# A change to a kernel

A Trainium2 kernel in raw Bass. Each change is traced through the code before it is run; then its result is given, and at the end why.

## The inputs

From the reference program:

~~~python
kernel_name = 'mk_xattn_ffn_d2_seqx_r4_8f49d8'
~~~

The reference program's inputs, by name, type and shape:

~~~text
x: float32 [8, 256, 256]
ctx_768: float32 [8, 256, 192]
mask_BxS_bf1: bool [8, 256]
mask_BxS2_bf1: bool [8, 256]
L0_xattn_Wq: float32 [256, 128]
L0_xattn_Wk: float32 [192, 128]
L0_xattn_Wv: float32 [192, 256]
L0_xattn_W_film_in: float32 [256, 512]
L0_xattn_b_film_in: float32 [512]
L0_xattn_W_film_out: float32 [256, 512]
L0_xattn_b_film_out: float32 [512]
L0_xattn_g_norm_in: float32 [256]
L0_xattn_b_norm_in: float32 [256]
L0_xattn_g_norm_out: float32 [256]
L0_xattn_b_norm_out: float32 [256]
L0_xattn_g_ffn: float32 [256]
L0_xattn_b_ffn: float32 [256]
L0_xattn_W1: float32 [256, 1024]
L0_xattn_b1: float32 [1024]
L0_xattn_W2: float32 [1024, 256]
L0_xattn_b2: float32 [256]
L0_xattn_log_dt: float32 [256]
L0_xattn_A_re: float32 [256, 64]
L0_xattn_A_im: float32 [256, 64]
L0_xattn_C_re: float32 [256, 64]
L0_xattn_C_im: float32 [256, 64]
L0_xattn_D_skip: float32 [256]
L0_xattn_mod_gate: float32 []
L0_ffn_q_nw: float32 [255, 256]
L0_ffn_q_nb: float32 [255]
L0_ffn_q_w1: float32 [256, 256, 16]
L0_ffn_q_b1: float32 [256, 16]
L0_ffn_q_w2: float32 [256, 16, 256]
L0_ffn_q_b2: float32 [256, 256]
L0_ffn_k_nw: float32 [255, 256]
L0_ffn_k_nb: float32 [255]
L0_ffn_k_w1: float32 [256, 256, 16]
L0_ffn_k_b1: float32 [256, 16]
L0_ffn_k_w2: float32 [256, 16, 256]
L0_ffn_k_b2: float32 [256, 256]
L0_ffn_v_nw: float32 [255, 256]
L0_ffn_v_nb: float32 [255]
L0_ffn_v_w1: float32 [256, 256, 16]
L0_ffn_v_b1: float32 [256, 16]
L0_ffn_v_w2: float32 [256, 16, 256]
L0_ffn_v_b2: float32 [256, 256]
L0_ffn_f_nw: float32 [255, 256]
L0_ffn_f_nb: float32 [255]
L0_ffn_f_w1: float32 [256, 256, 16]
L0_ffn_f_b1: float32 [256, 16]
L0_ffn_f_w2: float32 [256, 16, 256]
L0_ffn_f_b2: float32 [256, 256]
L1_xattn_wq: float32 [256, 256]
L1_xattn_bq: float32 [256]
L1_xattn_wk: float32 [192, 256]
L1_xattn_bk: float32 [256]
L1_xattn_wv: float32 [192, 256]
L1_xattn_bv: float32 [256]
L1_xattn_wo: float32 [256, 256]
L1_xattn_bo: float32 [256]
L1_ffn_router_w: float32 [256, 8]
L1_ffn_router_bias: float32 []
L1_ffn_gate_w: float32 [8, 256, 128]
L1_ffn_up_w: float32 [8, 256, 128]
L1_ffn_down_w: float32 [8, 128, 256]
L1_ffn_s_gate_w: float32 [256, 512]
L1_ffn_s_up_w: float32 [256, 512]
L1_ffn_s_down_w: float32 [512, 256]
~~~

## The kernel

This version passes the check below. Parts that the changes do not touch are left out, as marked.

~~~python
from contextlib import ExitStack
import numpy as np
import concourse.bass as bass
from concourse import mybir
ALU = mybir.AluOpType
ACT = mybir.ActivationFunctionType
AX_X = mybir.AxisListType.X
F32 = mybir.dt.float32
BF16 = mybir.dt.bfloat16
I32 = mybir.dt.int32
U8 = mybir.dt.uint8
P = 128
B = 8
S = 256
# ... lines 15 to 17 left out
ST = S // P
# ... lines 19 to 25 left out
NEG_MASK = -1e30
# ... lines 27 to 29 left out
H1, DH1 = 16, 16
# ... lines 31 to 50 left out
def reached(eng, signal, i, k=None):
    eng.wait_ge(signal.s, i * signal.per + (signal.per if k is None else k))
# ... lines 53 to 60 left out
def in_turns(eng, step, count=B):
    with eng.Fori(0, count - 1) as i:
        step(i, i + 1)
    step(count - 1, None)
# ... lines 65 to 78 left out
    def wait(self, n=None):
# ... lines 80 to 105 left out
    def sb(self, ctx, name, shape, dt=F32, side="left"):
        return ctx.enter_context(self.nc.sbuf_tensor(name, shape, dt, side=side))
# ... lines 108 to 148 left out
        def sb(name, shape, dt=F32):
            return core.sb(ctx, "a_" + name, shape, dt)
# ... lines 151 to 197 left out
def first_stage(core, ctx, kr, ki, weights, leaves, tokens):
    nc, dram = core.nc, core.dram
    R = H0 * ST
    HALF = R // 2
    HD = D // 2
    with ExitStack() as own:
        def sb(name, shape, dt=F32):
            return core.sb(own, name, shape, dt)
# ... lines 206 to 244 left out
        top = sb("a_top", [P, R, TOPK])
# ... lines 246 to 257 left out
        sig = core.flag
        masks, bias_cast, bias_rest = (core.sem("a_" + n) for n in ("masks", "bias_cast",
                                                                    "bias_rest"))
        x_var, x_rs, xn_sb = sig("a_x_var"), sig("a_x_rstd"), sig("a_xn")
        xT_ps, xT_sb = sig("a_xT_ps"), sig("a_xT_sb")
        proj_ps, proj_sb = sig("a_proj_ps"), sig("a_proj_sb")
        v_ps, v_sb = sig("a_v_ps"), sig("a_v_sb")
        score_ps, score_sb = sig("a_score_ps"), sig("a_score_sb")
        first8, left, taken = sig("a_max"), sig("a_left"), sig("a_taken")
        exps, ranked, etop_sb = sig("a_exps"), sig("a_ranked"), sig("a_etop")
        shares, scaled, mean_sb = sig("a_shares"), sig("a_scaled", 2), sig("a_mean")
        at_ps, at_sb = sig("a_attnT_ps"), sig("a_attnT_sb")
        ct_ps, ct_sb = sig("a_ctT_ps"), sig("a_ctT_sb")
        fin_ps, fout_ps, fout_sb = sig("a_film_in_ps"), sig("a_film_out_ps", ST), sig("a_film_out", ST)
        x1_sb, spec_ps, spec_sb = sig("a_x1"), sig("a_spec_ps"), sig("a_spec")
        y_sb, y_ps, xt_pre, xt_sb = sig("a_y"), sig("a_y_ps"), sig("a_xt_pre"), sig("a_xt")
        h_var, h_rs, h_sb = sig("a_h_var"), sig("a_h_rstd"), sig("a_h")
        hT_ps, hT_sb = sig("a_hT_ps"), sig("a_hT_sb")
        up_ps, up_sb = sig("a_up_ps", HC), sig("a_up", HC)
        dn_ps, dn_sb = sig("a_down_ps"), sig("a_down")
        o_var, o_rs, o_sb, done = sig("a_o_var"), sig("a_o_rstd"), sig("a_o"), sig("a_done")
        n_var = sig("a_next_var")
# ... lines 280 to 282 left out
        scale = float(DH0) ** -0.5
# ... lines 284 to 287 left out
        with nc.Block() as block:
# ... lines 289 to 443 left out
            def _(act):
                def bias_first():
                    act.wait_ge(bias_rest, 1)
                    act.activation(parts[:], bias[:], ACT.Copy).then_inc(bias_cast, 1)
                def bias_second():
                    act.wait_ge(bias_rest, 2)
                    for r in (slice(32, 64), slice(64, 65)):
                        act.activation(parts[r], bias[r], ACT.Copy).then_inc(bias_cast, 1)
                def bias_third():
                    act.wait_ge(bias_rest, 3)
                    act.activation(parts[64:65], bias[64:65], ACT.Copy).then_inc(bias_cast, 1)
                def x_normal(f):
# ... lines 456 to 460 left out
                    for t in range(ST):
                        n = f * ST + t
                        last = act.activation(xn[f % SLOTS][:, t, :], core.x[:, n, :], ACT.Identity,
                                              bias=x_off[:, n:n + 1], scale=x_r1[:, n:n + 1])
# ... lines 465 to 471 left out
                def values_out(f):
                    reached(act, v_ps, f)
                    act.activation(v[f % SLOTS][:], pB[:], ACT.Copy).then_inc(v_sb.s, 1)
                def exponents(b):
                    reached(act, first8, b)
                    released(act, mean_sb, b)
                    for j in range(R):
                        last = act.activation(prob[:, j, :], score[:, j, :], ACT.Exp,
                                              bias=nmax[:, j:j + 1], scale=scale)
                    last.then_inc(exps.s, 1)
                def projected(f):
                    reached(act, xT_ps, f)
                    act.activation(xnT[:], pA[:], ACT.Copy).then_inc(xT_sb.s, 1)
                    reached(act, proj_ps, f)
                    released(act, score_ps, f)
                    act.activation(qk[:], pB[:], ACT.Copy).then_inc(proj_sb.s, 1)
                def top_exponents(b):
                    reached(act, ranked, b)
                    act.activation(etop[:], etop[:], ACT.Exp, scale=scale
                                   ).then_inc(etop_sb.s, 1)
                def scaled_shares(b):
                    reached(act, shares, b)
                    reached(act, exps, b)
                    for n in range(2):
                        for j in range(n * HALF, (n + 1) * HALF):
                            last = act.activation(prob[:, j, :], prob[:, j, :], ACT.Copy,
                                                  scale=einv[:, j:j + 1])
                        last.then_inc(scaled.s, 1)
                def scores_out(f):
                    reached(act, score_ps, f)
                    released(act, left, f)
                    released(act, exps, f)
                    act.activation(score[:].rearrange("p (h t) s -> p h t s", h=H0), pW[:],
                                   ACT.Copy).then_inc(score_sb.s, 1)
                def kernel_out(n):
                    act.wait_ge(kdone, n + 1)
                    for q in range(4):
                        act.activation(*k_part(n, q), ACT.Copy).then_inc(khalf, 1)
                def step(i):
                    m, b, f, e, z = i, i + 1, i + 2, i - 1, i - 2
                    if has(m):
                        reached(act, at_ps, m)
                        act.activation(attnT[:], pW[:, 2], ACT.Copy).then_inc(at_sb.s, 1)
                    if has(f):
                        values_out(f)
                    if has(m):
                        reached(act, ct_ps, m)
                        act.activation(ctT[:], pC[:], ACT.Copy).then_inc(ct_sb.s, 1)
                    if has(e):
                        reached(act, h_rs, e)
                        released(act, hT_ps, e)
                        for t in range(ST):
                            last = act.activation(h[:, t, :], xt[e % 2][:, t, :], ACT.Identity,
                                                  bias=off[:, 0, t:t + 1], scale=rstd[:, 0, t:t + 1])
                        last.then_inc(h_sb.s, 1)
                    if has(z):
                        reached(act, o_rs, z)
                        released(act, done, z)
                        for t in range(ST):
                            last = act.activation(out[:, t, :], xr[:, t, :], ACT.Identity,
                                                  bias=off[:, 1, t:t + 1], scale=rstd[:, 1, t:t + 1])
                        last.then_inc(o_sb.s, 1)
                    if has(e):
                        reached(act, hT_ps, e)
                        released(act, up_ps, e)
                        for c in range(DC):
                            last = act.activation(hT[:, c, :], pA[:, c, :], ACT.Identity,
                                                  bias=b_ffn[:, c:c + 1], scale=g_ffn[:, c:c + 1])
# ... lines 540 to 544 left out
                    if has(m):
                        released(act, xt_sb, m)
                        for t in range(ST):
                            reached(act, fout_ps, m, t + 1)
                            act.activation(f_out[:, t, :], (pB, pC)[t][:].rearrange(
                                "p a s -> p (a s)"), ACT.Copy).then_inc(fout_sb.s, 1)
                    if has(e):
                        gelus(e, range(HC // 2))
                    if has(m):
                        reached(act, spec_ps, m)
                        released(act, y_sb, m)
                        act.activation(spec[:], pW[:, 0:2].rearrange("p c k d -> p c (k d)"),
                                       ACT.Copy).then_inc(spec_sb.s, 1)
# ... lines 558 to 567 left out
                act.activation(em1[:], tmp[6][:], ACT.Tanh, scale=0.5).then_inc(given, 1)
                act.wait_ge(asked, 2)
                act.activation(s_half[:], bhalf[:], ACT.Sin).then_inc(given, 1)
                act.activation(s_quart[:], bhalf[:], ACT.Sin, scale=0.5).then_inc(given, 1)
                act.wait_ge(loaded, 16 * N_LOADS)
                act.wait_ge(picked, 1)
                act.activation(vmask[:], vmask8[:], ACT.Identity, bias=neg_mask[:, 0:1],
                               scale=-NEG_MASK).then_inc(masks, 1)
                act.activation(tmask[:], tmask8[:], ACT.Copy, scale=1.0 / H0).then_inc(masks, 1)
# ... lines 577 to 595 left out
                for t, ps in ((kr, pC), (ki, pH)):
                    act.activation(t[:], ps[:], ACT.Copy).then_inc(spectrum_in, 1)
# ... lines 598 to 600 left out
            def _(dve):
# ... lines 602 to 611 left out
                def eight(b, r):
                    if r == 0:
                        reached_apart(dve, score_sb, b)
                        released(dve, exps, b)
                    elif r == 1:
# ... lines 617 to 619 left out
                    for j in range(R):
                        do.mark(dve.max(top[:, j, 8 * r:8 * r + 8], row_in(r, j)))
                    if r == 0:
                        do.wait()
                        dve.tensor_scalar(nmax[:], top[:, :, 0], -scale, None, ALU.mult
                                          ).then_inc(first8.s, 1)
                def take(r, rows, signal=None):
                    do.wait_apart()
                    for j in rows:
                        last = dve.match_replace(rest[:, j, :], top[:, j, 8 * r:8 * r + 8],
# ... lines 630 to 634 left out
                def shares_of(b):
                    reached(dve, etop_sb, b)
                    do(dve.tensor_reduce(einv[:], etop[:], AX_X, ALU.add))
# ... lines 638 to 651 left out
                def step(i):
# ... lines 653 to 699 left out
                    if has(b):
# ... lines 701 to 706 left out
                        dve.tensor_tensor(etop[:], top[:], top[:, :, 0].unsqueeze(2)
# ... lines 708 to 724 left out
                def exp(out, x):
# ... lines 726 to 736 left out
                    do(dve.tensor_scalar(tint[:], n, 127.0, float(1 << 23), ALU.add, ALU.mult))
# ... lines 738 to 802 left out
                def powers(tr, ti, count, base, square_last=True):
                    br, bi = base
                    have, cur = 1, 0
                    while have < count:
# ... lines 807 to 814 left out
                        if have == count and not square_last:
# ... lines 816 to 857 left out
            def _(pe):
# ... lines 859 to 908 left out
                def scores(f):
# ... lines 910 to 952 left out
                def step(i):
# ... lines 954 to 1035 left out
                    if has(f):
                        if has(m):
                            reached(pe, spec_sb, m)
                        scores(f)
                    if has(m):
# ... lines 1041 to 1043 left out
                        elif has(e):
# ... lines 1045 to 1060 left out
                scores(0)
# ... lines 1062 to 1064 left out
                scores(1)
# ... lines 1066 to 1084 left out
    def __init__(self, core, ctx, name, kinds, tiles=ST, lasting=False):
        self.core, self.kinds, self.tiles = core, kinds, tiles
# ... lines 1087 to 1222 left out
        self.earlier = core.sb(ctx, f"earlier_groups{nf}", [P, nf, NT + 1, NG8], BF16)
class Routing:
# ... lines 1225 to 1227 left out
        self.core, self.tokens, self.leaves = core, tokens, leaves
        self.places, self.rows, self.leaf_i, self.nw, self.xnT = places, rows, leaf_i, nw, xnT
        def sb(n, shape, dt=F32):
            return core.sb(ctx, "r_" + n, shape, dt)
# ... lines 1232 to 1265 left out
    def act_turned(self, act, b):
        act.wait_ge(self.T_ps, b + 1)
        act.activation(self.xnT[:, b], self.psT, ACT.Copy).then_inc(self.T_sb, 1)
# ... lines 1269 to 1321 left out
        groups, earlier = self.places.groups, self.places.earlier
# ... lines 1323 to 1384 left out
        self.core, self.leaf_i, self.weights = core, leaf_i, weights
# ... lines 1386 to 1397 left out
def group_products(core, name, first, nf, leaves, weights, places, rows, beside, gelu=False,
# ... lines 1399 to 1402 left out
    with ExitStack() as own:
        def sb(n, shape, dt=F32):
            return core.sb(own, f"{name}_{n}", shape, dt)
# ... lines 1406 to 1476 left out
        with nc.Block() as block:
# ... lines 1478 to 1577 left out
            def _(act):
                def turned(f, t):
# ... lines 1580 to 1583 left out
                    act.activation(xT[:, :, t * P:(t + 1) * P],
                                   psX[n % 2][:, 0:(DC + 1) * P].rearrange("p (c k) -> p c k",
                                                                           k=P), ACT.Copy
                                   ).then_inc(x_sb, 1)
                def fetch(f, u, g):
# ... lines 1589 to 1594 left out
                    act.activation(w1[n % 3][:], weights.w1[:, :, bass.ds(g * P, P)], ACT.Copy
# ... lines 1596 to 1616 left out
                for n, (f, u) in enumerate(order):
# ... lines 1618 to 1624 left out
                    elif u + 3 >= UNITS and f + 1 < nf:
                        turned(f + 1, u + 3 - UNITS)
            @block.vector
            def _(dve):
# ... lines 1629 to 1643 left out
                def steps(f, k):
                    if k == 0:
# ... lines 1646 to 1649 left out
                        do(dve.scalar_tensor_tensor(reach[:], reach[:], float(NT - 1),
                                                    leaves.group_no[:], ALU.min, ALU.add))
                    else:
# ... lines 1653 to 1656 left out
                        do(dve.tensor_reduce(passed[:], below[:], AX_X, ALU.add))
                        dve.tensor_tensor(step[:, f:f + 1], passed[:, 1:2], passed[:, 0:1],
                                          ALU.subtract).then_inc(steps_at, 1)
                def slots(f, k):
# ... lines 1661 to 1668 left out
                    elif nf == 1:
                        do(dve.tensor_reduce(slot[:, f, :], at[:], AX_X, ALU.add))
                        do(dve.tensor_copy(core.back[:, f, :], slot[:, f, :]))
                    else:
                        do(dve.tensor_reduce(slot[:, f, :], at[:], AX_X, ALU.add))
# ... lines 1674 to 1702 left out
                def locate():
# ... lines 1704 to 1706 left out
                    do.mark(dve.scalar_tensor_tensor(place, tile, -float(P), slot[:, 0, :],
# ... lines 1708 to 1746 left out
                def add(f, u, g):
# ... lines 1748 to 1753 left out
                    elif u < NT:
# ... lines 1755 to 1813 left out
                for n, (f, u) in enumerate(order):
# ... lines 1815 to 1823 left out
                    elif f + 1 < nf and 0 <= u - SOON[f] < AHEAD:
# ... lines 1825 to 1828 left out
            def _(pe):
# ... lines 1830 to 1859 left out
                def count(f):
# ... lines 1861 to 1877 left out
                def words_of(f):
# ... lines 1879 to 1881 left out
                    elif route:
# ... lines 1883 to 1898 left out
                def rank_later(f, u):
# ... lines 1900 to 1903 left out
                    if u == 5:
                        count(2)
# ... lines 1906 to 1909 left out
                if route:
                    route.pe_turn(pe, 0)
                    for i in range(route.ITEMS + 2):
# ... lines 1913 to 1920 left out
                        if i == B + 3:
                            count(0)
# ... lines 1923 to 1925 left out
                        if i == 2 * B + 3:
                            count(1)
                        if i == 2 * B + 5:
                            rank(1)
                else:
                    count(0)
# ... lines 1932 to 1948 left out
                for n, (f, u) in enumerate(order):
                    if u + 3 < NT:
                        turn(f, u + 3)
                    elif u + 3 >= UNITS and f + 1 < nf:
# ... lines 1953 to 1959 left out
def token_attention(core, leaves, weights, places, rows, leaf_i):
    nc, dram = core.nc, core.dram
    MASKED, SLOTS4 = 127, 4
    with ExitStack() as own:
        def sb(n, shape, dt=F32):
            return core.sb(own, "t_" + n, shape, dt)
# ... lines 1966 to 1987 left out
        mchain, ychain, cchain = (core.sem("t_dve_" + n) for n in ("max", "y", "count"))
        PART = ST * 16
        with nc.Block() as block:
# ... lines 1991 to 2023 left out
            def _(act):
                def turned(b, n):
# ... lines 2026 to 2028 left out
                    act.activation(qkT[n][:], psQ[n][:], ACT.Copy).then_inc(qk_sb[n], 1)
                def weigh(b):
                    act.wait_ge(max_sb, b + 1)
                    for t in range(ST):
                        last = act.activation(p[:, t, :], psS[:, t, :], ACT.Exp,
                                              bias=nmx[:, t:t + 1], scale=float(D) ** -0.5,
                                              accum_out=total[b % 2][:, t:t + 1])
                    last.then_inc(p_sb, 1)
                def y_turned(b):
# ... lines 2038 to 2040 left out
                    act.activation(yT[:], psY[:], ACT.Copy).then_inc(yT_sb, 1)
# ... lines 2042 to 2059 left out
            def _(dve):
                def maximum(b):
# ... lines 2062 to 2065 left out
                    do(dve.tensor_reduce(mx[:], psS[:], AX_X, ALU.max))
                    dve.tensor_scalar(nmx[:], mx[:], -float(D) ** -0.5, None, ALU.mult
# ... lines 2068 to 2133 left out
            def _(pe):
# ... lines 2135 to 2146 left out
                def scores(b):
# ... lines 2148 to 2186 left out
                    if b:
                        pe.wait_ge(leaf_sb, b)
                    for h in range(2):
                        for c, k in enumerate((P, MASKED)):
                            last = pe.matmul(psF[:, h, :], leaves.path[0:k, c, h * P:(h + 1) * P],
                                             side[0:k, c, :], start=(c == 0), stop=(c == 1))
                    last.then_inc(f_ps, 1)
                def look_up(b):
                    pe.wait_ge(leaf_sb, b + 1)
                    if b:
                        pe.wait_ge(g_sb, b)
                    for t in range(ST):
                        for h in range(2):
                            last = pe.matmul(psG[:, t, :], leaf[:, h, t * P:(t + 1) * P],
                                             leaves.table[:, h, :], start=(h == 0), stop=(h == 1))
                    last.then_inc(g_ps, 1)
                for k in range(B + 3):
                    a, b, c, d = k, k - 1, k - 2, k - 3
                    if c == 0:
                        pe.wait_ge(loaded, 16 * 3)
                    if a < B:
                        turn(a, 0)
                    if 0 <= c < B:
                        turn_y(c)
                    if a < B:
                        turn(a, 1)
                    if 0 <= d < B:
                        look_up(d)
                    if 0 <= b < B:
                        turn_probs(b)
                    if 0 <= c < B:
                        logits(c)
                    if a < B:
                        scores(a)
                    if 0 <= b < B:
                        values(b)
                    if 0 <= c < B:
                        follow(c)
QC = H1 // 4
HALVES = 2
SUM_ROW = DH1
def past(eng, signal, count):
    if count > 0:
        eng.wait_ge(signal.s, count)
class SecondWeights:
    LOADS = 7 + H1
    def __init__(self, core, ctx):
        self.dram = core.dram
        def sb(n, shape):
            return core.sb(ctx, "c_" + n, shape, side="right")
        wq, wk = sb("wq", [P, DC, QC * P]), sb("wk", [CP, 2, QC * P])
        wv, wo = sb("wv", [CP, 2, D]), sb("wo", [P, DC, D])
        bq, bk = sb("bq", [P, QC]), sb("bk", [P, QC])
        bv, bo = sb("bv", [P, D]), sb("bo", [P, D])
        self.buffers = wq, wk, wv, wo, bq, bk, bv, bo
        self.loaded = core.lasting_sem("c_loaded")
    def load(self, sp):
        wq, wk, wv, wo, bq, bk, bv, bo = self.buffers
        dram = self.dram
        def load(out, in_):
            sp.dma_start(out, in_).then_inc(self.loaded, 16)
        load(wq[:], dram["c_wq"].rearrange("(c p) n -> p c n", p=P))
        load(wk[:], dram["c_wk"].rearrange("(c p) n -> p c n", p=CP))
        load(wv[:], dram["L1_xattn_wv"].rearrange("(c p) n -> p c n", p=CP))
        load(bq[:], dram["c_bq"])
        load(bk[:], dram["c_bk"])
        load(bv[:], dram["L1_xattn_bv"].partition_broadcast(P))
        load(bo[:], dram["L1_xattn_bo"].partition_broadcast(P))
        for h in range(H1):
            r = h % 8 * DH1
            load(wo[r:r + DH1, h // 8, :], dram["c_wo"][32 * h:32 * h + DH1, :])
def second_attention(core, weights, last, ahead, moe_front):
    nc, dram = core.nc, core.dram
    QK_SLOTS = 3
    with ExitStack() as own:
        def sb(n, shape, dt=F32):
            return core.sb(own, "c_" + n, shape, dt)
        wq, wk, wv, wo, bq, bk, bv, bo = weights.buffers
        loaded, N_LOADS = weights.loaded, weights.LOADS
        xn, xnT = sb("xn", [P, ST, D]), sb("xnT", [P, DC, S])
# ... lines 2267 to 2272 stand in the diff
        att, attnT = sb("att", [P, ST, D]), sb("attnT", [P, DC, S])
        norms = Norms(core, own, "c", 1)
        psA = core.ps(own, "c_psA", [P, 4, ST, S])
        psY = [core.ps(own, f"c_psY{n}", [P, 2, S]) for n in range(4)]
        ready, blank = core.sem("c_ready"), core.sem("c_blank")
        ahead_ps, ahead_sb = core.sem("c_first_chunk_ps"), core.sem("c_first_chunk_sb")
        x_in = [core.sem(f"c_x_in{b}") for b in range(B)]
        sig = core.flag
        bias_in, norm, done = (sig("c_" + n) for n in ("bias_in", "norm", "done"))
        xT_ps, xT_sb, v_ps, v_sb, at_ps, at_sb, f_ps = (
            sig("c_" + n) for n in ("xT_ps", "xT_sb", "v_ps", "v_sb", "at_ps", "at_sb", "f_ps"))
# ... lines 2284 to 2290 stand in the diff
        KEYS_AT, QUERIES_AT = (2, 2), (2, 3)
        SHIFTS_AT, SUMS_AT, TURNED_AT = (0, 1), (0, 3), (3, 0)
        def keys_at(b, n):
            return psY[0] if (b, n) == (0, 1) else psY[KEYS_AT[n]]
        with nc.Block() as block:
            @block.sync
            def _(sp):
                ahead.load(sp)
            @block.gpsimd
            def _(pool):
                def tiles(b):
                    return core.x[:, b * ST:(b + 1) * ST, :]
                def front(b):
                    for t in range(b * ST, (b + 1) * ST):
                        pool.indirect_dma_start(
                            core.x[:, t, :], None, core.sorted_y[3],
                            bass.IndirectOffsetOnAxis(core.back[:, 0, t:t + 1], 0),
                            compute_op=ALU.add).then_inc(x_in[b], 16)
                def front_root(b):
                    do = Chain(pool, pchain, b, 1)
                    reached(pool, norms.var, b)
                    rstd_of(pool, do, norms.rstd[:, 0, :], norms.mv[:, 0, :, 1], norms.half[:]
                            ).then_inc(norms.rs.s, 1)
                    do.end()
                def front_bias(b):
                    reached(pool, norm, b)
                    pool.tensor_tensor(tiles(b), tiles(b),
                                       bo[:].unsqueeze(1).to_broadcast([P, ST, D]),
                                       ALU.add).then_inc(bias_in.s, 1)
                pool.memset(norms.half[:], -0.5).then_inc(ready, 1)
                pool.wait_ge(last.added, 16 * NT)
                front(0)
                pool.wait_ge(ready, 1)
                front_root(0)
                front(1)
                pool.wait_ge(loaded, 16 * N_LOADS)
                for j in range(4):
                    pool.wait_ge(ready, 1 + j)
                    pool.affine_select(out=bk[:], in_=bk[:], compare_op=ALU.not_equal, fill=-1.0,
                                       base=-(32 * j + SUM_ROW), pattern=[[0, QC]],
                                       channel_multiplier=1).then_inc(ready, 1)
                front_bias(0)
                front_root(1)
                front_bias(1)
                for b in range(2, B):
                    front(b)
                    front_root(b)
                    front_bias(b)
                moe_front.set_half(pool)
                moe_front.root(pool, 0)
            @block.scalar
            def _(act):
                def turned_x(b):
                    reached(act, xT_ps, b)
                    act.activation(xnT[:], psY[1][:], ACT.Copy).then_inc(xT_sb.s, 1)
                def queries(b, n):
                    reached(act, q_ps, b, n + 1)
                    for c in range(2):
                        last = act.activation(qT[b % QK_SLOTS][:, 2 * n + c, :],
# ... lines 2350 to 2355 stand in the diff
                                   ).then_inc(exps.s, 1)
                def heads(b, n):
                    reached(act, o_ps, b, n + 1)
                    act.activation(attT[:, 2 * n:2 * n + 2, :], psY[SUMS_AT[n]][:], ACT.Copy
                                   ).then_inc(o_sb.s, 1)
                def turned_back(b):
                    reached(act, at_ps, b)
                    act.activation(attnT[:], psY[1][:], ACT.Copy).then_inc(at_sb.s, 1)
                def moe_turned():
                    act.wait_ge(ahead_ps, 1)
                    act.activation(moe_front.xnT[:, 0, :], psY[2][:].rearrange("p a s -> p (a s)"),
                                   ACT.Copy).then_inc(ahead_sb, 1)
                    reached(act, moe_front.t_ps, 0)
                    act.activation(moe_front.xnT[:, 1, :], psY[1][:].rearrange("p a s -> p (a s)"),
                                   ACT.Copy).then_inc(moe_front.t_sb.s, 1)
                act.wait_ge(loaded, 16 * N_LOADS)
                turned_x(0)
                queries(0, 0)
# ... lines 2374 to 2386 stand in the diff
                    if n < B:
                        turned_x(n)
                    if b < B:
# ... lines 2390 to 2395 stand in the diff
            @block.vector
            def _(dve):
                def rows_of(b):
                    return lambda t: core.x[:, b * ST + t, :]
                def statistics(b):
                    dve.wait_ge(x_in[b], 16 * ST)
                    if b:
                        reached(dve, norm, b - 1)
                    do = Chain(dve, nchain, b, ST)
                    for t in range(ST):
                        do.mark(dve.bn_stats(norms.st[:, t, :], rows_of(b)(t)))
                    do.wait()
                    for t in range(ST):
                        last = dve.bn_aggr(norms.mv[:, 0, t, :], norms.st[:, t, :])
                    last.then_inc(norms.var.s, 1)
                    do.end()
                def normalise(b):
                    if b:
                        reached(dve, xT_ps, b - 1)
                    norms.normal(dve, b, 0, xn, rows_of(b)).then_inc(norm.s, 1)
                def values(b):
                    reached(dve, v_ps, b)
                    heads_of = [t.rearrange("p t (h d) -> p t h d", h=H1) for t in (
                        psY[1][:], bv[:].unsqueeze(1).to_broadcast([P, ST, D]))]
                    dve.tensor_tensor(v[b % 2][:, :, :, 0:DH1], *heads_of, ALU.add
                                      ).then_inc(v_sb.s, 1)
                def keys(b, n):
                    reached(dve, k_ps, b, n + 1)
                    dve.tensor_tensor(kT[b % QK_SLOTS][:, 2 * n:2 * n + 2, :], keys_at(b, n)[:],
                                      bk[:, 2 * n:2 * n + 2].unsqueeze(2).to_broadcast([P, 2, S]),
# ... lines 2426 to 2433 stand in the diff
                    rows = qT[b % QK_SLOTS][:, 2 * n:2 * n + 2, :]
                    dve.tensor_tensor(rows, psY[SHIFTS_AT[n]][:], rows, ALU.add
                                      ).then_inc(m_sb.s, 1)
                def divided(b, n):
                    do = Chain(dve, dchain, HALVES * b + n, 1)
                    reached(dve, t_ps, b, n + 1)
                    o = psY[TURNED_AT[n]][:].rearrange("p t (h d) -> p t h d", d=32)
                    do(dve.reciprocal(total[:, n], o[:, :, :, SUM_ROW]))
                    dve.tensor_tensor(
                        att[:, :, n * P:(n + 1) * P].rearrange("p t (h d) -> p t h d", d=DH1),
                        o[:, :, :, 0:DH1],
                        total[:, n].unsqueeze(3).to_broadcast([P, ST, H1 // 2, DH1]),
                        ALU.mult).then_inc(t_sb.s, 1)
                    do.end()
                def finish(b):
                    reached(dve, f_ps, b)
                    reached(dve, bias_in, b)
                    x_i = core.x[:, b * ST:(b + 1) * ST, :]
                    dve.tensor_tensor(x_i, psY[2][:], x_i, ALU.add).then_inc(done.s, 1)
                for t in v:
                    dve.memset(t[:], 0.0).then_inc(blank, 1)
                dve.memset(top[:], 0.0).then_inc(blank, 1)
                dve.wait_ge(blank, 3)
                for t in v:
                    dve.memset(t[:, :, :, SUM_ROW:SUM_ROW + 1], 1.0).then_inc(blank, 1)
                statistics(0)
                normalise(0)
                dve.wait_ge(blank, 5)
                dve.wait_ge(loaded, 16 * N_LOADS)
                dve.wait_ge(ready, READY)
                keys(0, 0)
                keys(0, 1)
                statistics(1)
                for b in range(B + 2):
                    pp, p, n = b - 2, b - 1, b + 1
                    if b == B:
                        moe_front.statistics(dve, 0)
                    if b < B:
                        maximum(b, 0)
                    if n < B:
                        normalise(n)
                    if 0 <= pp < B:
                        finish(pp)
                    if b == B:
                        moe_front.normalise(dve, 0)
                    if b < B:
                        maximum(b, 1)
                    if 0 <= p < B:
                        divided(p, 0)
                    if b < B:
                        values(b)
                        shift_rows(b, 0)
                    if n < B:
                        keys(n, 0)
                    if b < B:
                        maximum(b, 2)
                    if n + 1 < B:
                        statistics(n + 1)
                    if b < B:
                        maximum(b, 3)
                    if 0 <= p < B:
                        divided(p, 1)
                    if b < B:
                        shift_rows(b, 1)
                    if n < B:
                        keys(n, 1)
            @block.tensor
            def _(pe):
                def x_turned(b):
                    reached(pe, norm, b)
                    if b:
                        reached(pe, v_sb, b - 1)
                    for t in range(ST):
                        for c in range(DC):
                            last = pe.transpose(psY[1][:, c, t * P:(t + 1) * P],
                                                xn[:, t, c * P:(c + 1) * P], core.ident[:])
                    last.then_inc(xT_ps.s, 1)
                def value_product(b):
                    if b > 1:
                        reached(pe, at_sb, b - 2)
                    elif b:
                        reached(pe, m_sb, 0, 2)
                    else:
                        reached(pe, xT_sb, 0)
                    for g in range(ST):
                        for k in range(2):
                            at = b * S + g * P
                            last = pe.matmul(psY[1][:, g, :], core.ctxT[:, k, at:at + P],
                                             wv[:, k, :], start=(k == 0), stop=(k == 1))
                    last.then_inc(v_ps.s, 1)
                def head_product(out, w, src, n, signal):
                    for c in range(2):
                        at = (2 * n + c) * P
                        for k in range(2):
                            last = pe.matmul(out[:, c, :], w[:, k, at:at + P], src(k),
                                             start=(k == 0), stop=(k == 1))
                    last.then_inc(signal.s, 1)
                def query_product(b, n):
                    reached(pe, xT_sb, b)
                    if n == 0:
                        reached(pe, k_sb, b, 1)
                    elif b > 1:
                        reached(pe, o_sb, b - 2, 2)
                    elif b:
                        reached(pe, q_sb, 0, 2)
                    head_product(psY[QUERIES_AT[n]], wq, lambda k: xnT[:, k, :], n, q_ps)
                def key_product(b, n):
                    if n and b:
                        reached(pe, q_sb, b, 1)
                    elif b > 2:
                        reached(pe, done, b - 3)
                    elif b == 2:
                        reached(pe, k_sb, 1, 2)
                    elif b:
# ... lines 2548 to 2553 stand in the diff
                    reached(pe, k_sb, b, c // 2 + 1)
                    if c == 3:
                        reached(pe, exps, b, 1)
# ... lines 2557 to 2563 stand in the diff
                            last = pe.matmul(psA[:, r, t, :], q[rows, c, t * P:(t + 1) * P],
                                             k[rows, c, :], start=True, stop=True)
                    last.then_inc(scores.s, 1)
                def shift_turned(b, n):
                    reached(pe, maxes, b, 2 * (n + 1))
                    if n and b + 1 < B:
                        reached(pe, xT_sb, b + 1)
                    elif n:
                        reached(pe, v_sb, b)
                    elif b:
                        reached(pe, o_sb, b - 1, 1)
                    else:
                        reached(pe, k_sb, 0, 2)
                    for c in range(2):
                        for t in range(ST):
                            last = pe.transpose(psY[SHIFTS_AT[n]][:, c, t * P:(t + 1) * P],
                                                top[:, 2 * n + c, t, :], core.ident[:])
                    last.then_inc(m_ps.s, 1)
                def keyed_product(b, c):
# ... lines 2583 to 2591 stand in the diff
                        for r in range(4):
                            rows = slice(32 * r, 32 * r + SUM_ROW + 1)
                            last = pe.matmul(psA[:, r, g, :], k[rows, c, g * P:(g + 1) * P],
                                             q[rows, c, :], start=True, stop=True)
                    last.then_inc(keyed.s, 1)
                def value_sums(b, n):
                    reached(pe, v_sb, b)
                    if n:
                        reached(pe, t_sb, b, 1)
                    elif b:
                        reached(pe, t_sb, b - 1, 2)
                    else:
                        reached(pe, m_sb, 0, 1)
                    for c in range(2):
                        reached(pe, exps, b, 2 * n + c + 1)
                        for g in range(ST):
                            for r in range(4):
                                last = pe.matmul(psY[SUMS_AT[n]][32 * r:32 * r + 32, c, :],
                                                 v[b % 2][:, g, 4 * (2 * n + c) + r, :],
                                                 probT[2 * n + c][:, r, g, :],
                                                 start=(g == 0), stop=(g == ST - 1))
                    last.then_inc(o_ps.s, 1)
                def heads_turned(b, n):
                    reached(pe, o_sb, b, n + 1)
                    if n and b + 1 < B:
                        reached(pe, m_sb, b + 1, 1)
                    elif n == 0 and b + 1 < B:
                        reached(pe, q_sb, b + 1, 2)
                    elif n == 0:
                        reached(pe, o_sb, b - 1, 2)
                    for t in range(ST):
                        for c in range(2):
                            last = pe.transpose(psY[TURNED_AT[n]][:, t, c * P:(c + 1) * P],
                                                attT[:, 2 * n + c, t * P:(t + 1) * P],
                                                core.ident[:])
                    last.then_inc(t_ps.s, 1)
                def shares_turned(b):
                    reached(pe, t_sb, b)
                    if b + 1 < B:
                        reached(pe, m_sb, b + 1, 2)
                    else:
                        reached(pe, moe_front.t_sb, 0)
                    for t in range(ST):
                        for c in range(DC):
                            last = pe.transpose(psY[1][:, c, t * P:(t + 1) * P],
                                                att[:, t, c * P:(c + 1) * P], core.ident[:])
                    last.then_inc(at_ps.s, 1)
                def moe_turn():
                    reached(pe, moe_front.norm, 0)
                    reached(pe, done, B - 2)
                    moe_front.chunk_turned(pe, psY[2][:].rearrange("p a s -> p (a s)"), 0
                                           ).then_inc(ahead_ps, 1)
                    reached(pe, at_sb, B - 2)
                    moe_front.chunk_turned(pe, psY[1][:].rearrange("p a s -> p (a s)"), 1
                                           ).then_inc(moe_front.t_ps.s, 1)
                def output_product(b):
                    reached(pe, at_sb, b)
                    if b + 2 < B:
                        reached(pe, k_sb, b + 2, 2)
                    elif b + 1 < B:
                        reached(pe, done, b - 1)
                    else:
                        pe.wait_ge(ahead_sb, 1)
                    for t in range(ST):
                        for c in range(DC):
                            last = pe.matmul(psY[2][:, t, :], attnT[:, c, t * P:(t + 1) * P],
                                             wo[:, c, :], start=(c == 0), stop=(c == DC - 1))
                    last.then_inc(f_ps.s, 1)
                pe.wait_ge(loaded, 16 * N_LOADS)
                key_product(0, 0)
                key_product(0, 1)
                x_turned(0)
                query_product(0, 0)
                query_product(0, 1)
                for b in range(B + 2):
                    pp, p, n = b - 2, b - 1, b + 1
                    if b < B:
                        score_product(b, 0)
                    if 0 <= p < B:
                        value_sums(p, 0)
                    if 0 <= pp < B:
                        shares_turned(pp)
                    if 0 <= p < B:
                        keyed_product(p, 2)
                    if 0 <= pp < B:
                        output_product(pp)
                    if b < B:
                        score_product(b, 1)
                    if 0 <= p < B:
                        heads_turned(p, 0)
                    if b < B:
                        value_product(b)
                    if 0 <= p < B:
                        keyed_product(p, 3)
                    if b == B:
                        moe_turn()
                    if b < B:
                        shift_turned(b, 0)
                    if n < B:
# ... lines 2691 to 2712 left out
MT = 4
# ... lines 2714 to 2720 left out
        def sb(n, shape, dt=F32):
            return core.sb(ctx, "m_" + n, shape, dt)
# ... lines 2723 to 2750 left out
        self.core = core
# ... lines 2752 to 2778 left out
def moe(core, weights, front):
    nc, dram = core.nc, core.dram
    TURNS = B * S // MS
    with ExitStack() as own:
        def sb(n, shape, dt=F32):
            return core.sb(own, "m_" + n, shape, dt)
# ... lines 2785 to 2787 left out
        top = sb("max", [P, MT])
# ... lines 2789 to 2798 left out
        sig = core.flag
        norm, t_ps, t_sb = front.norm, front.t_ps, front.t_sb
        r_ps, cen, exps, weights, shared, out_sb = (
            sig("m_" + n) for n in ("r_ps", "centred", "exps", "weights", "shared", "out_sb"))
        g_ps, g_sb, a_sb, d_ps = (sig("m_" + n, NU) for n in ("g_ps", "g_sb", "a_sb", "d_ps"))
        d_sb = sig("m_d_sb", NE - 1)
# ... lines 2805 to 2808 left out
        with nc.Block() as block:
# ... lines 2810 to 2820 left out
            def _(act):
                def transposed(b):
                    reached(act, t_ps, b)
                    released(act, g_ps, b)
                    act.activation(xnT[:].rearrange("p c s -> p (c s)"),
                                   psX[:].rearrange("p t d -> p (t d)"), ACT.Copy
                                   ).then_inc(t_sb.s, 1)
                def step(i, b):
                    for u in range(NU):
                        if u == 1:
                            reached(act, cen, i)
                            act.activation(score[:], score[:], ACT.Exp).then_inc(exps.s, 1)
# ... lines 2833 to 2842 left out
            def _(dve):
                def router_logits(do, i):
                    reached(dve, r_ps, i)
                    lg = psD[:, 0, 0:MT * NE].rearrange("p (t e) -> p t e", e=NE)
                    do(dve.tensor_reduce(top[:], lg, AX_X, ALU.max))
                    dve.tensor_tensor(score[:], lg, top[:].unsqueeze(2).to_broadcast(e8),
                                      ALU.subtract).then_inc(cen.s, 1)
                e8 = [P, MT, NE]
                def router_weights(do, i):
                    reached(dve, exps, i)
                    do(dve.tensor_reduce(total[:], score[:], AX_X, ALU.add))
# ... lines 2854 to 2867 left out
                    do(dve.tensor_reduce(wt[:], above[:], AX_X, ALU.add))
                    do(dve.tensor_scalar(wt[:], wt[:], TOPE - 0.5, None, ALU.is_lt))
                    do(dve.tensor_tensor(wt[:], wt[:], score[:], ALU.mult))
                    do(dve.tensor_reduce(total[:], wt[:], AX_X, ALU.add))
# ... lines 2872 to 2973 left out
        core = Core(nc, ctx, dram)
# ... lines 2975 to 3000 left out
def _layout(inputs):
# ... lines 3002 to 3023 left out
    def padded(w):
        out = np.zeros((w.shape[0], H1, 32), w.dtype)
        out[:, :, 0:DH1] = w.reshape(-1, H1, DH1)
# ... lines 3027 to 3069 left out
~~~

## The check

Each version is built for the chip and then run in the instruction-level simulator with its race detector on. The run must end, and the outputs must be finite and agree with the reference within bounds. A version can fail by a data race, a semaphore race, a deadlock, NaN or inf, wrong values, a read of memory that it has not written, or a refusal by the build. The simulator fills memory that was never written with NaN and refuses most reads of bytes that still belong to an earlier tile.

## Change 1, to the kernel above

~~~diff
--- before.py
+++ after.py
@@ -2267,6 +2267,7 @@
         qT, kT = ([sb(f"{w}{n}", [P, QC, S]) for n in range(QK_SLOTS)] for w in ("qT", "kT"))
         v = [sb(f"v{n}", [P, ST, H1, 32]) for n in range(2)]
         top = sb("max", [P, QC, ST, P])
+        raw = [sb(f"raw{n}", [P, 2, ST, S]) for n in range(2)]
         probT = [sb(f"probT{c}", [P, 4, ST, S]) for c in range(QC)]
         attT = sb("attT", [P, QC, S])
         total = sb("total", [P, HALVES, ST, H1 // 2])
@@ -2284,7 +2285,8 @@
         q_ps, q_sb, k_ps, k_sb, m_ps, m_sb, o_ps, o_sb, t_ps, t_sb = (
             sig("c_" + n, HALVES) for n in ("q_ps", "q_sb", "k_ps", "k_sb", "max_ps", "max_sb",
                                             "o_ps", "o_sb", "t_ps", "t_sb"))
-        scores, maxes = sig("c_scores", QC), sig("c_maxes", QC)
+        scores, halved, copied, maxes = (sig("c_" + n, QC) for n in (
+            "scores", "halved", "copied", "maxes"))
         keyed, exps = sig("c_keyed", QC), sig("c_exps", QC)
         nchain, dchain, pchain = (core.sem("c_" + n) for n in ("dve_norm", "dve", "pool"))
         READY = 1 + 4
@@ -2350,6 +2352,13 @@
                                               psY[QUERIES_AT[n]][:, c, :], ACT.Identity,
                                               bias=bq[:, 2 * n + c:2 * n + c + 1])
                     last.then_inc(q_sb.s, 1)
+                def copy(b, c):
+                    reached(act, scores, b, c + 1)
+                    if c >= 2:
+                        reached(act, maxes, b, c - 1)
+                    elif b:
+                        reached(act, maxes, b - 1, c + 3)
+                    act.activation(raw[c % 2][:], psA[:, 2:4], ACT.Copy).then_inc(copied.s, 1)
                 def weigh(b, c):
                     reached(act, keyed, b, c + 1)
                     act.activation(probT[c][:], psA[:], ACT.Exp, scale=float(DH1) ** -0.5
@@ -2374,13 +2383,21 @@
                 queries(0, 1)
                 for b in range(B + 2):
                     pp, p, n = b - 2, b - 1, b + 1
+                    if b < B:
+                        copy(b, 0)
                     if 0 <= p < B:
                         heads(p, 0)
                     if 0 <= pp < B:
                         turned_back(pp)
                     if 0 <= p < B:
                         weigh(p, 2)
+                    if b < B:
+                        copy(b, 1)
+                    if 0 <= p < B:
                         weigh(p, 3)
+                    if b < B:
+                        copy(b, 2)
+                    if 0 <= p < B:
                         if p == B - 1:
                             moe_turned()
                         heads(p, 1)
@@ -2390,6 +2407,9 @@
                         weigh(b, 0)
                     if n < B:
                         queries(n, 0)
+                    if b < B:
+                        copy(b, 3)
+                    if n < B:
                         queries(n, 1)
                     if b < B:
                         weigh(b, 1)
@@ -2426,8 +2446,11 @@
                                       ALU.add).then_inc(k_sb.s, 1)
                 def maximum(b, c):
                     reached(dve, scores, b, c + 1)
-                    out = top[:, c].rearrange("p t (r k) -> p r t k", k=32)
-                    dve.tensor_reduce(out[:, :, :, SUM_ROW], psA[:], AX_X, ALU.max
+                    out = top[:, c].rearrange("p t (r k) -> p r t k", k=32)[:, :, :, SUM_ROW]
+                    dve.tensor_reduce(out[:, 0:2], psA[:, 0:2], AX_X, ALU.max
+                                      ).then_inc(halved.s, 1)
+                    reached(dve, copied, b, c + 1)
+                    dve.tensor_reduce(out[:, 2:4], raw[c % 2][:], AX_X, ALU.max
                                       ).then_inc(maxes.s, 1)
                 def shift_rows(b, n):
                     reached(dve, m_ps, b, n + 1)
@@ -2548,6 +2571,9 @@
                         reached(pe, q_sb, 0, 1)
                     head_product(keys_at(b, n), wk, lambda k: core.ctxT[:, k, b * S:(b + 1) * S], n,
                                  k_ps)
+                def scores_read(b, count):
+                    reached(pe, halved, b, count)
+                    reached(pe, copied, b, count)
                 def score_product(b, c):
                     q, k = qT[b % QK_SLOTS], kT[b % QK_SLOTS]
                     reached(pe, q_sb, b, c // 2 + 1)
@@ -2557,7 +2583,7 @@
                     elif b:
                         reached(pe, exps, b - 1, c + 2)
                     elif c:
-                        reached(pe, maxes, 0, c)
+                        scores_read(0, c)
                     for t in range(ST):
                         for r in range(4):
                             rows = slice(32 * r, 32 * r + DH1)
@@ -2583,9 +2609,9 @@
                     q, k = qT[b % QK_SLOTS], kT[b % QK_SLOTS]
                     reached(pe, m_sb, b, c // 2 + 1)
                     if c < 2:
-                        reached(pe, maxes, b, c + 3)
+                        scores_read(b, c + 3)
                     elif b + 1 < B:
-                        reached(pe, maxes, b + 1, c - 1)
+                        scores_read(b + 1, c - 1)
                     else:
                         reached(pe, exps, b, c)
                     for g in range(ST):
~~~

### Trace

**Step 1. Inventory, in the order of the diff.**
- H1: new SBUF tensors `raw0` and `raw1`, [128, 2, 2, 256] F32.
- H2: signals `halved` and `copied`, per = QC = 4, beside `scores` and `maxes`.
- H3: ACT function `copy(b, c)` reads `psA[:, 2:4]`, writes `raw[c % 2]` and increments `copied`.
- H4, H5: ACT program gains `copy(b, 0..3)` at four places.
- H6: `maximum` becomes two reductions: `psA[:, 0:2]` with `halved`, `raw[c % 2]` with `maxes`.
- H7: PE helper `scores_read` waits on `halved` and `copied`.
- H8: `score_product` for b = 0, c = 1, 2 uses it.
- H9: `keyed_product` uses it in two branches.

**Step 2. Shapes and engines.** `top[:, c]` is [P, 2, 128]. The rearrangement gives [P, 4, 2, 32] and the index `SUM_ROW` = 16 gives [P, 4, 2]. `out[:, 0:2]` is [P, 2, 2]; `psA[:, 0:2]` is [P, 2, 2, 256], which reduces over X to [P, 2, 2]. `raw` has the same shape for `out[:, 2:4]`. The ACT copy has equal shapes on both sides, F32, PSUM to SBUF. ScalarE and VectorE may both read PSUM, and each reduction has one input.

**Step 3. Do ACT and DVE collide in `psA`?** One r of `psA` holds 2 × 256 × 4 = 2048 B, one bank. With `psA` 4 banks and four `psY` of 2 KiB, all 8 banks are filled. DVE reads banks r = 0, 1 and ACT reads r = 2, 3. The Trainium skill's PSUM page says that two engines on one bank and quadrant at once raise an error, and that different banks run clean. The split lies on a bank boundary, so simultaneous reads are separate.

**Step 4. Can PE overwrite scores before both readers finish?** The visible waits give this sequence on `psA`:
- score(b,0) waits exps(b-1, 2).
- keyed(b-1,2) waits `scores_read(b, 1)`.
- score(b,1) waits exps(b-1, 3); keyed(b-1,3) waits `scores_read(b, 2)`.
- score(b,2) waits exps(b-1, 4); keyed(b,0) waits `scores_read(b, 3)`.
- score(b,3) waits exps(b, 1); keyed(b,1) waits `scores_read(b, 4)`.

For b = 3, keyed(2,2) waits `halved` ≥ 13 and `copied` ≥ 13, which are both halves of score(3,0). At b = 0, score(0,1) waits both at 1, score(0,2) both at 2, keyed(0,0) both at 3, and score(0,3) follows exps ≥ 1. At the end, keyed(7,2) waits exps(7, 2) and keyed(7,3) waits exps(7, 3), with the last scores already covered by keyed(7,1) at 32. Every overwrite has both readers behind it.

**Step 5. Reuse of `raw`.** copy(b,2) writes `raw[0]` after maxes(b, 1), which is maximum(b,0), its last reader. copy(b,3) waits maxes(b, 2). copy(b,0) waits maxes(b-1, 3), maximum(b-1,2); copy(b,1) waits maxes(b-1, 4). For b = 3, c = 0 the value is 8 + 3 = 11, the eleventh maximum, which is (2,2). At b = 0 the first two copies meet fresh buffers. The DVE read waits `reached(dve, copied, b, c + 1)`, so the bytes exist before the read.

**Step 6. `top` and the semaphores.** `shift_turned` waits maxes(b, 2(n+1)), raised by the second reduction. The first precedes it on DVE, whose queue the skill's PSUM page calls strict FIFO; moreover keyed work and the pattern `last.then_inc` show one increment standing for earlier instructions of that engine. The two reductions write different r, so nothing passes from one to the other. The next write of `top[:, c]` follows `shift_rows`, which waits `m_ps`. `halved` is raised by DVE alone and `copied` by ACT alone, each four times per b: 32 in all. No wait can be met by a foreign increment.

**Step 7. Does copy(b,0) block ACT?** It stands before heads(p,0). score(b,0) needs q_sb(b,1), k_sb(b,1) and exps(p,2), all from the preceding trip, and stands first in the PE trip. maximum(p,2) is also a preceding-trip item. This copy can always proceed.

**Step 8. copy(b,1), between weigh(p,2) and weigh(p,3).** PE before score(b,1) runs value_sums(p,0), shares_turned(pp), keyed(p,2) and output_product(pp). They need copied(b,1), already issued, turned_back(pp), earlier on ACT, and k_sb(b,2), from the preceding DVE trip. exps(p,3) comes from weigh(p,2). DVE reaches maximum(b,1) after finish(pp), whose `f_ps` is before score(b,1) on PE. For weigh(p,3), PE passes heads_turned(p,0), fed by heads(p,0), and value_product(b), fed by turned_back(pp), then keyed(p,3) with both counts at 2. At b = 1, value_product waits m_sb(0,2), from DVE's trip 0. No loop appears.

**Step 9. copy(b,2), before heads(p,1) and turned_x(n).** score(b,2) lies in lines 2691 to 2712, left out. Its own waits (exps(p,4), q_sb(b,2), k_sb(b,2)) are earlier items. shift_turned(b,0) before it needs maxes(b,2), met by copy(b,1), and o_sb(p,1). key_product(n,0) needs at most done(n-3) = done(pp). x_turned(n) needs norm(n) and v_sb(b), neither behind copy(b,2). Only heads_turned(p,1) or query_product(n,0) ahead of score(b,2) would close a cycle. Those places cannot be seen; weigh(b,0) after heads(p,1) and turned_x(n) on ACT, and divided(p,1) after maximum(b,3) on DVE, fit the harmless order.

**Step 10. copy(b,3), between queries(n,0) and queries(n,1).** score(b,3) needs exps(b,1), from weigh(b,0), ahead on ACT. DVE reaches maximum(b,3) through keys(n,0) and maximum(b,2), which do not need it. A cycle needs shift_turned(b,1) or keyed(b,1) before query_product(n,0) on PE, or query_product(n,1) results before score(b,3). DVE's order, maximum(b,3), divided(p,1), shift_rows(b,1), keys(n,1), and key_product(n,1)'s wait on q_sb(n,1) are compatible with query(n,0) early. The line is hidden, so this remains a residual risk. At b = 7 the queries vanish; at b = 8 and 9 no copy runs, so moe_turned is unaffected.

**Step 11. Space.** `raw` adds 2 × 4096 = 8 KiB per partition. The visible attention tensors come to about 80 KiB, with about 14 KiB of its weights on the right; the `ahead` weights are left out, so no total can be formed. Two more semaphores join roughly forty here, of the 256 on the core, of which some are reserved.

**Step 12. Weighing.** The arithmetic is unchanged, since a maximum over an exact F32 copy is the same maximum. The riskiest access is the ACT read of `psA[:, 2:4]` against PE's next write, closed by `reached(pe, copied, b, count)` in `scores_read`. What remains is the hidden PE order (deadlock) and the hidden SBUF total. The forecast is a pass.

Verdict before the run: it passes the check (chance of passing: 83 in 100).

### Result

The version passed the check. It also gave the right result on a Trainium2 chip.

## Why change 1 passed

A near version failed with a data race:

~~~text
PsumBankConflict: PSUM bank conflict (core 0): DVE READ(c_psA) and the earlier PE WRITE(c_psA) both use PSUM bank 0, partitions 0-31, and nothing orders them: the earlier instruction is PE instruction #2553 and engine DVE is only synchronized with PE instructions through #2552.
Prior Instruction I-25494 :  PE Matmult out=[dt.float32@c_psA_set+256:[[2048, 128], [1, 256]]] in=[dt.float32@c_kT0_set:[[1024, 16], [1, 256]], dt.float32@c_qT0_set+128:[[1024, 16], [1, 128]]] start_tensor_calc=True stop_tensor_calc=True tile_size=(32, 128) tile_position=(0, 0) 
[cut]
~~~

From that version to this one (the hunks that bear on the fault; 5 others are left out):

~~~diff
--- before.py
+++ after.py
@@ -2285,6 +2286,7 @@
             sig("c_" + n, HALVES) for n in ("q_ps", "q_sb", "k_ps", "k_sb", "max_ps", "max_sb",
                                             "o_ps", "o_sb", "t_ps", "t_sb"))
-        scores, maxes = sig("c_scores", QC * ST), sig("c_maxes", QC * ST)
-        keyed, exps = sig("c_keyed", QC * ST), sig("c_exps", QC * ST)
+        scores, halved, copied, maxes = (sig("c_" + n, QC) for n in (
+            "scores", "halved", "copied", "maxes"))
+        keyed, exps = sig("c_keyed", QC), sig("c_exps", QC)
         nchain, dchain, pchain = (core.sem("c_" + n) for n in ("dve_norm", "dve", "pool"))
         READY = 1 + 4
@@ -2351,9 +2353,15 @@
                                               bias=bq[:, 2 * n + c:2 * n + c + 1])
                     last.then_inc(q_sb.s, 1)
+                def copy(b, c):
+                    reached(act, scores, b, c + 1)
+                    if c >= 2:
+                        reached(act, maxes, b, c - 1)
+                    elif b:
+                        reached(act, maxes, b - 1, c + 3)
+                    act.activation(raw[c % 2][:], psA[:, 2:4], ACT.Copy).then_inc(copied.s, 1)
                 def weigh(b, c):
-                    for g in range(ST):
-                        reached(act, keyed, b, ST * c + g + 1)
-                        act.activation(probT[c][:, :, g, :], psA[:, :, g, :], ACT.Exp,
-                                       scale=float(DH1) ** -0.5).then_inc(exps.s, 1)
+                    reached(act, keyed, b, c + 1)
+                    act.activation(probT[c][:], psA[:], ACT.Exp, scale=float(DH1) ** -0.5
+                                   ).then_inc(exps.s, 1)
                 def heads(b, n):
                     reached(act, o_ps, b, n + 1)
@@ -2427,9 +2446,11 @@
                                       ALU.add).then_inc(k_sb.s, 1)
                 def maximum(b, c):
-                    out = top[:, c].rearrange("p t (r k) -> p r t k", k=32)
-                    for t in range(ST):
-                        reached(dve, scores, b, ST * c + t + 1)
-                        dve.tensor_reduce(out[:, :, t, SUM_ROW], psA[:, :, t, :], AX_X, ALU.max
-                                          ).then_inc(maxes.s, 1)
+                    reached(dve, scores, b, c + 1)
+                    out = top[:, c].rearrange("p t (r k) -> p r t k", k=32)[:, :, :, SUM_ROW]
+                    dve.tensor_reduce(out[:, 0:2], psA[:, 0:2], AX_X, ALU.max
+                                      ).then_inc(halved.s, 1)
+                    reached(dve, copied, b, c + 1)
+                    dve.tensor_reduce(out[:, 2:4], raw[c % 2][:], AX_X, ALU.max
+                                      ).then_inc(maxes.s, 1)
                 def shift_rows(b, n):
                     reached(dve, m_ps, b, n + 1)
@@ -2551,22 +2572,25 @@
                     head_product(keys_at(b, n), wk, lambda k: core.ctxT[:, k, b * S:(b + 1) * S], n,
                                  k_ps)
+                def scores_read(b, count):
+                    reached(pe, halved, b, count)
+                    reached(pe, copied, b, count)
                 def score_product(b, c):
                     q, k = qT[b % QK_SLOTS], kT[b % QK_SLOTS]
                     reached(pe, q_sb, b, c // 2 + 1)
                     reached(pe, k_sb, b, c // 2 + 1)
+                    if c == 3:
+                        reached(pe, exps, b, 1)
+                    elif b:
+                        reached(pe, exps, b - 1, c + 2)
+                    elif c:
+                        scores_read(0, c)
                     for t in range(ST):
-                        if c == 3:
-                            reached(pe, exps, b, t + 1)
-                        elif b:
-                            reached(pe, exps, b - 1, ST * (c + 1) + t + 1)
-                        elif c:
-                            reached(pe, maxes, 0, ST * (c - 1) + t + 1)
                         for r in range(4):
                             rows = slice(32 * r, 32 * r + DH1)
                             last = pe.matmul(psA[:, r, t, :], q[rows, c, t * P:(t + 1) * P],
                                              k[rows, c, :], start=True, stop=True)
-                        last.then_inc(scores.s, 1)
+                    last.then_inc(scores.s, 1)
                 def shift_turned(b, n):
-                    reached(pe, maxes, b, ST * 2 * (n + 1))
+                    reached(pe, maxes, b, 2 * (n + 1))
                     if n and b + 1 < B:
                         reached(pe, xT_sb, b + 1)
@@ -2585,16 +2609,16 @@
                     q, k = qT[b % QK_SLOTS], kT[b % QK_SLOTS]
                     reached(pe, m_sb, b, c // 2 + 1)
+                    if c < 2:
+                        scores_read(b, c + 3)
+                    elif b + 1 < B:
+                        scores_read(b + 1, c - 1)
+                    else:
+                        reached(pe, exps, b, c)
                     for g in range(ST):
-                        if c < 2:
-                            reached(pe, maxes, b, ST * (c + 2) + g + 1)
-                        elif b + 1 < B:
-                            reached(pe, maxes, b + 1, ST * (c - 2) + g + 1)
-                        else:
-                            reached(pe, exps, b, ST * (c - 1) + g + 1)
                         for r in range(4):
                             rows = slice(32 * r, 32 * r + SUM_ROW + 1)
                             last = pe.matmul(psA[:, r, g, :], k[rows, c, g * P:(g + 1) * P],
                                              q[rows, c, :], start=True, stop=True)
-                        last.then_inc(keyed.s, 1)
+                    last.then_inc(keyed.s, 1)
                 def value_sums(b, n):
                     reached(pe, v_sb, b)
~~~

The access most easily broken is a read of `psA` on one engine beside another engine's use of the same bank. One `r` of `psA` is 2 × 256 × 4 = 2048 B, one bank, so `t` = 0 and `t` = 1 share it.

The near version raised `scores` once per `t`. DVE then read `psA[:, :, t, :]` for `t` = 0 while PE was writing `t` = 1. The message's output `c_psA_set+256` and its operand `c_qT0_set+128`, with 16 rows, fit `score_product` at `r` = 0, `t` = 1, `c` = 0. DVE was synchronized through #2552, and the write is #2553. The reader is likely the first reduction of `maximum`; its instruction is not printed.

Here `last.then_inc(scores.s, 1)` stands after both `t`, and DVE meets it through `reached(dve, scores, b, c + 1)`. The kernel before this change was protected by the same whole-chunk wait. The new parallel readers split by `r`: DVE takes `psA[:, 0:2]`, ACT `psA[:, 2:4]`, two banks each. PE writes again only after `scores_read`, or after an `exps` count that follows it.

The deciding rule, that different addresses in one bank × quadrant still collide and different banks do not, is the PSUM skill page's. The message applies it.

The trace in hindsight. The forecast was right. Steps 3 and 4 decided it: bank split by `r`, then both readers awaited before each overwrite. The recounts hold: 13, 32, 11, about 80 KiB plus 8 KiB.

Step 9 is false in "Only heads_turned(p,1) or query_product(n,0) ahead of score(b,2) would close a cycle": `keyed_product(b, 0)` would too, since `scores_read(b, 3)` needs `copy(b, 2)`, and so would `shift_turned(b, 1)`, which waits for four `maxes`. Step 10's list is short in the same way: `shift_turned(b, 1)` or `keyed_product(b, 1)` ahead of score(b,3) would close a cycle wherever `query_product(n, 0)` stands, since both wait for reads of that score.

Steps 9 and 10 rested on the left-out PE order, and step 11 on an unseen total. The passed check settles both doubts: no deadlock arose and the build found space. The steps never said outright that `scores` is raised only after both `t` halves, the point the near version breaks.

To carry over. When a change splits PSUM work for finer signalling or for two readers, compute which bank each piece lies in: a split by `r` here separates banks, while a split by `t` leaves a reader and PE's next write in one bank.
